# A change to a kernel

A Trainium2 kernel in raw Bass. Each change is traced through the code before it is run; then its result is given, and at the end why.

## The inputs

The reference program's inputs, by name, type and shape:

~~~text
x: float32 [8, 128, 16, 16]
L0_conv_Wq: float32 [128, 128]
L0_conv_bq: float32 [128]
L0_conv_Wk: float32 [128, 128]
L0_conv_bk: float32 [128]
L0_conv_Wv: float32 [128, 128]
L0_conv_bv: float32 [128]
L1_conv_w_in: float32 [256, 128]
L1_conv_b_in: float32 [256]
L1_conv_dw_w: float32 [224, 1, 7, 7]
L1_conv_dw_b: float32 [224]
L1_conv_pw0_w: float32 [64, 32]
L1_conv_pw0_b: float32 [64]
L1_conv_pw1_w: float32 [128, 64]
L1_conv_pw1_b: float32 [128]
L1_conv_w_out: float32 [128, 128]
L1_conv_b_out: float32 [128]
~~~

## The kernel

This version passes the check below.

~~~python
from contextlib import ExitStack
import concourse.bass as bass
from concourse import mybir
F32 = mybir.dt.float32
ALU = mybir.AluOpType
ACT = mybir.ActivationFunctionType
AX_X = mybir.AxisListType.X
C = 128
B, H, W = 8, 16, 16
HW = H * W
NTOK = B * HW
S = 4
GN = 4
K = 7
PAD = K // 2
GC = C // H
PITCH = W + PAD
ROW = 160
BW = B * W
CH = 512
NCH = NTOK // CH
IPC = CH // HW
QUAD = 4
EPS = 1e-5
POOL_CHUNKS = (0, 1)
POOL_RESIDUAL = (2, 3)
ACT_IMAGES = (3, 5, 7)
WARM = (6, 3, 6, 8, 3, 3, 6)
POOL_QUADS = (1, 2)
ACT_QUADS = (3, 4, 5)
COUT = 16
PW0_AFTER = 8
ROWS = IPC * H + (IPC - 1) * PAD
STACK = PAD + (ROWS + 2 * PAD) * PITCH
OFF_BLOCK = -1e30
DIMS = (C // 4, C // 2, C)
DVE_CH = 32
DVE_AT = DIMS[2] - DVE_CH
ACCS = 2
PARTS = ((0, 0, 4, 0, 32), (1, 0, 4, 0, 64), (1, 32, 4, 1, 0), (2, 0, DVE_AT // GC, 1, 32))
GROUPS = [(part, j) for part in PARTS for j in range(part[2])]
G0 = [[part[0] for part, _ in GROUPS].index(s) for s in range(3)]
NGR = [[part[0] for part, _ in GROUPS].count(s) for s in range(3)]
NG = sum(NGR)
NQ = NG // QUAD
EARLY = [("wq", C), ("wk", C), ("wv", C), ("ident", C), ("offmask", C), ("blk", GC),
         ("bq", 1), ("bk", 1), ("bv", 1), ("b_inA", 1), ("b_inB", 1), ("pw0_b", 1), ("pw1_b", 1),
         ("b_out", 1), ("eps", 1), ("dw_b", NG)]
LATE = [("dve_taps", K * K), ("dve_bias", 1), ("w_in", 2 * C), ("pw0", DIMS[1]), ("pw1", C), ("w_out", C)]
def columns(layout):
    at, out = 0, {}
    for name, n in layout:
        out[name] = (at, at + n)
        at += n
    return out, at
E_COL, E_N = columns(EARLY)
L_COL, L_N = columns(LATE)
def build(nc, x, gavg, early, late, taps, out):
    with ExitStack() as ctx:
        def sb(name, shape):
            return ctx.enter_context(nc.sbuf_tensor(name, shape, F32))
        def sem(name):
            return ctx.enter_context(nc.semaphore(name))
        x_sb = sb("x_sb", [C, B, H, W])
        x1 = sb("x1", [C, B, H, W])
        x1n = sb("x1n", [C, B, HW])
        g_sb = sb("g_sb", [C, C])
        e_sb = sb("e_sb", [C, E_N])
        l_sb = sb("l_sb", [C, L_N])
        taps_sb = sb("taps_sb", [C, NG, K, H])
        toep = sb("toep", [C, NG, K, GC, H])
        abcA = sb("abcA", [C, H, ROW])
        abcB = sb("abcB", [C, H, ROW])
        cin = sb("cin", [C, NG, ROW])
        cout = x1n[:, :, :].rearrange("p b n -> p (b n)").rearrange("p (g n) -> p g n", n=BW)
        dw = [sb("dw0", [C, H, BW]),
              x_sb[:, :, :, :].rearrange("p b h w -> p (b h w)").rearrange("p (h n) -> p h n", h=H),
              sb("dw2", [C, H, BW])]
        abcU = sb("abcU", [C, NCH, STACK])
        stack = sb("stack", [C, STACK])
        acc = sb("acc", [C, ACCS, ROWS, W])
        p0 = abcA[:, :, :].rearrange("p h r -> p (h r)")[0:DIMS[1], 0:NTOK].rearrange("p (k h n) -> p k h n", k=NCH, h=H)
        dwU = abcU[:, :, :].rearrange("p k n -> p (k n)")[:, 0:NCH * ROWS * W].rearrange(
            "p (k n) -> p k n", k=NCH)
        staged = sb("staged", [C, 2 * IPC, H, W])
        room = [[t[:, :, :].rearrange("p h n -> p (h n)"), 0] for t in (dw[0], dw[2])]
        def tmp(*shape):
            n = 1
            for d in shape:
                n *= d
            r = next(r for r in room if r[1] + n <= NTOK)
            at, r[1] = r[1], r[1] + n
            names = "abc"[:len(shape)]
            dims = {m: d for m, d in zip(names, shape)}
            return r[0][:, at:at + n].rearrange(f"p ({' '.join(names)}) -> p {' '.join(names)}", **dims)
        st = sb("st", [C, B, 6])
        colsum = tmp(B, H, S)
        sums = tmp(2, B, H)
        pairs = tmp(len(POOL_CHUNKS) * IPC, HW // 2)
        dev = sb("dev", [C, B, 2])
        dev2 = sb("dev2", [C, B, 2])
        vpart = sb("vpart", [C, B, 2])
        std = sb("std", [C, B])
        warm = sb("warm", [C, 3])
        a1 = sb("a1", [C, B])
        b1 = sb("b1", [C, B])
        scaled = tmp(2, B, H)
        normed = tmp(2, B, H)
        q_sb = tmp(C)
        k_sb = tmp(C)
        v_sb = tmp(C)
        score = tmp(C)
        nmax = sb("nmax", [C, 1])
        probs = tmp(C)
        rsum = sb("rsum", [C, 1])
        rinv = sb("rinv", [C, 1])
        pnorm = tmp(C)
        pT = tmp(C)
        o_sb = tmp(B, H)
        mdiff = sb("mdiff", [C, B])
        msum = sb("msum", [C, B])
        m2 = sb("m2", [C, B])
        rcen = tmp(B, H)
        rsq = sb("rsq", [C, B])
        within = sb("within", [C, B])
        vbias = sb("vbias", [C, 1])
        xrow = tmp(B, H)
        yrow = tmp(B, H)
        ysum = sb("ysum", [C, B])
        yd = tmp(B, H)
        yd2 = tmp(B, H)
        yq = sb("yq", [C, B])
        v2 = sb("v2", [C, B])
        std2 = sb("std2", [C, B])
        a2 = sb("a2", [C, B])
        b2 = sb("b2", [C, B])
        bank = [ctx.enter_context(nc.psum_tensor(f"bank{i}", [C, CH], F32)) for i in range(8)]
        conv_bank = [bank[4], bank[5], bank[6]]
        psM, psV = bank[6], bank[7]
        psQ, psK, psVt, psS = bank[0], bank[1], bank[2], bank[3]
        psP, psO = bank[4], bank[0]
        unread = bank[5]
        def ecol(name, rows=C):
            a, b = E_COL[name]
            return e_sb[0:rows, a:b]
        def lcol(name, rows=C):
            a, b = L_COL[name]
            return l_sb[0:rows, a:b]
        x_in = [sem(f"x_in{i}") for i in range(NCH)]
        gavg_in, early_in, late_in = sem("gavg_in"), sem("early_in"), sem("late_in")
        taps_in = [sem(f"taps_in{i}") for i in range(3)]
        pairs_done, colsum_pool = sem("pairs_done"), sem("colsum_pool")
        stats_done, mean_ps, vpart_done, var_ps = sem("stats_done"), sem("mean_ps"), sem("vpart_done"), sem("var_ps")
        std_done, std2_done = sem("std_done"), sem("std2_done")
        normed_done, qk_ps, v_ps, q_done, k_done, v_done = (
            sem("normed_done"), sem("qk_ps"), sem("v_ps"), sem("q_done"), sem("k_done"), sem("v_done"))
        score_ps, score_done, exp_done, pnorm_done = sem("score_ps"), sem("score_done"), sem("exp_done"), sem("pnorm_done")
        pT_ps, pT_done, o_ps = sem("pT_ps"), sem("pT_done"), sem("o_ps")
        ysum_done, mean2_ps, v2_done, var2_ps = sem("ysum_done"), sem("mean2_ps"), sem("v2_done"), sem("var2_ps")
        affine_done, vbias_done = sem("affine_done"), sem("vbias_done")
        x1n_dve, x1n_act = sem("x1n_dve"), sem("x1n_act")
        inA_ps, inB_ps, inA_done, inB_done = sem("inA_ps"), sem("inB_ps"), sem("inA_done"), sem("inB_done")
        toep_dve, toep_pool, toep_act = sem("toep_dve"), sem("toep_pool"), sem("toep_act")
        inU_done, stack_in, tap_step, stack_done, stack_back, moved = (
            sem("inU_done"), sem("stack_in"), sem("tap_step"), sem("stack_done"), sem("stack_back"), sem("moved"))
        p0_done = sem("p0_done")
        o_done, x1_pool, x1_biased, staged_done = sem("o_done"), sem("x1_pool"), sem("x1_biased"), sem("staged_done")
        cin_in = [sem(f"cin_in{g}") for g in range(NG)]
        conv_ps, conv_done = sem("conv_ps"), sem("conv_done")
        dw_in = [sem(f"dw_in{i}") for i in range(3)]
        h0_done, pw0_ps, h1_done, pw1_ps, h2_done, out_ps = (
            sem("h0_done"), sem("pw0_ps"), sem("h1_done"), sem("pw1_ps"), sem("h2_done"), sem("out_ps"))
        y_done = [sem("y_pool"), sem("y_dve")]
        stored = sem("stored")
        dve_step = sem("dve_step")
        pads_done, padsU_done = sem("pads_done"), sem("padsU_done")
        x1n_need = []
        for k in range(NCH):
            upto = range((k + 1) * IPC)
            x1n_need.append((len([b for b in upto if b not in ACT_IMAGES]), len([b for b in upto if b in ACT_IMAGES])))
        def inner(t):
            return t[:, :, PAD:PAD + B * PITCH].rearrange("p h (b s) -> p b h s", s=PITCH)[:, :, :, 0:W]
        def pair(t, k):
            return t[:, :, k * IPC * W:(k + 1) * IPC * W]
        def channels(tile, first, g):
            (_, _, n, _, _), j = GROUPS[g]
            return tile[first + j:first + j + n * (GC - 1) + 1:n, :, :]
        def send_back(queue, g):
            stage, first = GROUPS[g][0][0:2]
            queue.dma_start(channels(dw[stage], first, g), cout[:, g % COUT, :]).then_inc(dw_in[stage], 16)
        def cout_free(eng, g):
            if g >= COUT:
                s = GROUPS[g - COUT][0][0]
                eng.wait_ge(dw_in[s], 16 * NGR[s])
        def toep_ready(q):
            if q in POOL_QUADS:
                return toep_pool, POOL_QUADS.index(q) + 1
            if q in ACT_QUADS:
                return toep_act, ACT_QUADS.index(q) + 1
            return toep_dve, len([i for i in range(q + 1) if i not in POOL_QUADS + ACT_QUADS])
        block = ctx.enter_context(nc.Block())
        @block.sync
        def _(sp):
            for k in range(NCH):
                sp.dma_start(x_sb[:, k * IPC:(k + 1) * IPC, :, :].rearrange("c b h w -> c b (h w)"),
                             x[k * IPC:(k + 1) * IPC].rearrange("b c h w -> c b (h w)")).then_inc(x_in[k], 16)
            sp.dma_start(e_sb[:, :], early).then_inc(early_in, 16)
            for s in range(3):
                sp.dma_start(taps_sb[:, G0[s]:G0[s] + NGR[s]], taps[:, G0[s]:G0[s] + NGR[s]]).then_inc(taps_in[s], 16)
            sp.dma_start(l_sb[:, :], late).then_inc(late_in, 16)
            sp.wait_ge(pads_done, 1)
            for g in range(NG):
                tile, first = GROUPS[g][0][3:5]
                sp.wait_ge((inA_done, inB_done)[tile], NCH)
                sp.dma_start(cin[:, g, :], channels((abcA, abcB)[tile], first, g)).then_inc(cin_in[g], 16)
            sp.wait_ge(stack_done, 1)
            sp.dma_start(dwU[DVE_AT:C], acc[:, 0, :, :].rearrange("p h w -> p (h w)")).then_inc(stack_back, 16)
            for k in range(NCH):
                sp.wait_ge(y_done[k // 2], k % 2 + 1)
                sp.dma_start(out[k * IPC:(k + 1) * IPC].rearrange("b c h w -> c b (h w)"),
                             x1[:, k * IPC:(k + 1) * IPC, :, :].rearrange("c b h w -> c b (h w)")
                             ).then_inc(stored, 16)
            sp.wait_ge(stored, 16 * NCH)
        @block.gpsimd
        def _(pool):
            for k in POOL_CHUNKS:
                im = slice(k * IPC, (k + 1) * IPC)
                pool.wait_ge(x_in[k], 16)
                xs = x_sb[:, im].rearrange("p b h w -> p (b h w)").rearrange("p (n s) -> p n s", s=2)
                nc.gpsimd.tensor_tensor(pairs[:, im], xs[:, :, 0], xs[:, :, 1], ALU.add).then_inc(pairs_done, 1)
                pool.wait_ge(pairs_done, k + 1)
                ps = pairs[:, im].rearrange("p b n -> p (b n)").rearrange("p (n s) -> p n s", s=2)
                nc.gpsimd.tensor_tensor(colsum[:, im].rearrange("p b h v -> p (b h v)"), ps[:, :, 0], ps[:, :, 1],
                                        ALU.add).then_inc(colsum_pool, 1)
            nc.gpsimd.memset(abcA[:, :, :], 0.0)
            nc.gpsimd.memset(abcB[:, :, :], 0.0).then_inc(pads_done, 1)
            pool.wait_ge(early_in, 16)
            def matrices(q, blocks=range(GC)):
                for c in blocks:
                    ins = nc.gpsimd.tensor_scalar(
                        toep[:, q * QUAD:(q + 1) * QUAD, :, c, :], taps_sb[:, q * QUAD:(q + 1) * QUAD],
                        ecol("blk")[:, c:c + 1], 1.0, ALU.mult, ALU.mult)
                    if c == GC - 1:
                        ins.then_inc(toep_pool, 1)
            for q in POOL_QUADS[0:2]:
                if (q + 1) * QUAD > G0[1]:
                    pool.wait_ge(taps_in[1], 16)
                if q != POOL_QUADS[1]:
                    matrices(q)
                    continue
                matrices(q, range(0, 2))
                pool.wait_ge(o_done, 1)
                for k in POOL_RESIDUAL:
                    im = slice(k * IPC, (k + 1) * IPC)
                    nc.gpsimd.tensor_tensor(
                        x1[:, im].rearrange("p b h w -> p (b h) w"), x_sb[:, im].rearrange("p b h w -> p (b h) w"),
                        o_sb[:, im].rearrange("p b h -> p (b h)").unsqueeze(2).to_broadcast([C, IPC * H, W]),
                        ALU.add).then_inc(x1_pool, 1)
                nc.gpsimd.memset(abcU[:, :, :], 0.0).then_inc(padsU_done, 1)
                matrices(q, range(2, GC))
            pool.wait_ge(inU_done, NCH)
            pool.dma_start(stack[:, :], abcU[DVE_AT:C, :, :]).then_inc(stack_in, 16)
            pool.wait_ge(x1n_dve, B - len(ACT_IMAGES))
            pool.wait_ge(x1n_act, len(ACT_IMAGES))
            pool.wait_ge(x1_pool, len(POOL_RESIDUAL))
            for k in range(NCH):
                im = slice(k * IPC, (k + 1) * IPC)
                nc.gpsimd.tensor_scalar(x1[:, im], x1[:, im], ecol("b_out"), 1.0, ALU.add, ALU.mult
                                        ).then_inc(x1_biased, 1)
            for g in range(G0[2]):
                pool.wait_ge(conv_done, g + 1)
                send_back(pool, g)
                if g == G0[1] - 1:
                    pool.wait_ge(dw_in[0], 16 * NGR[0])
                    pool.wait_ge(inA_done, NCH)
                    for k in range(NCH):
                        at = pair(dw[0][0:DIMS[0]], k).rearrange("p h (b w) -> p b h w", w=W)
                        nc.gpsimd.tensor_tensor(at, inner(abcA)[0:DIMS[0], k * IPC:(k + 1) * IPC], at, ALU.mult
                                                ).then_inc(h0_done, 1)
            pool.wait_ge(dw_in[1], 16 * NGR[1])
            for k in range(NCH):
                pool.wait_ge(p0_done, k + 1)
                at = pair(dw[1][0:DIMS[1]], k)
                nc.gpsimd.tensor_tensor(at, p0[:, k], at, ALU.mult).then_inc(h1_done, 1)
            pool.wait_ge(x1_biased, NCH)
            for k in range(2):
                im = slice(k * IPC, (k + 1) * IPC)
                pool.wait_ge(staged_done, k + 1)
                nc.gpsimd.tensor_tensor(x1[:, im], x1[:, im], staged[:, im], ALU.add).then_inc(y_done[0], 1)
        @block.scalar
        def _(act):
            act.dma_start(g_sb[:, :], gavg).then_inc(gavg_in, 16)
            act.wait_ge(gavg_in, 16)
            nc.scalar.activation(warm[:, 0:1], g_sb[:, 0:1], ACT.Sqrt)
            act.wait_ge(early_in, 16)
            act.wait_ge(var_ps, 1)
            nc.scalar.activation(std[:, :], psV[:, 0:B], ACT.Sqrt, bias=ecol("eps")).then_inc(std_done, 1)
            nc.scalar.activation(warm[:, 1:2], g_sb[:, 0:1], ACT.Exp)
            act.wait_ge(qk_ps, 1)
            nc.scalar.activation(q_sb[:, :], psQ[:, 0:C], ACT.Identity, bias=ecol("bq")).then_inc(q_done, 1)
            act.wait_ge(qk_ps, 2)
            nc.scalar.activation(k_sb[:, :], psK[:, 0:C], ACT.Identity, bias=ecol("bk")).then_inc(k_done, 1)
            act.wait_ge(v_ps, 1)
            nc.scalar.copy(v_sb[:, :], psVt[:, 0:C]).then_inc(v_done, 1)
            act.wait_ge(score_done, 1)
            nc.scalar.activation(probs[:, :], score[:, :], ACT.Exp, bias=nmax[:, :], accum_out=rsum[:, :]
                                 ).then_inc(exp_done, 1)
            nc.scalar.activation(warm[:, 2:3], g_sb[:, 0:1], ACT.Sqrt)
            act.wait_ge(taps_in[2], 16)
            def matrices(q, c):
                ins = nc.scalar.activation(toep[:, q * QUAD:(q + 1) * QUAD, :, c, :],
                                           taps_sb[:, q * QUAD:(q + 1) * QUAD], ACT.Copy,
                                           scale=ecol("blk")[:, c:c + 1])
                if c == GC - 1:
                    ins.then_inc(toep_act, 1)
            for c in range(GC):
                matrices(ACT_QUADS[0], c)
            act.wait_ge(var2_ps, 1)
            nc.scalar.activation(std2[:, :], psV[:, 0:B], ACT.Sqrt, bias=ecol("eps"), scale=8.0 / (GN * HW)
                                 ).then_inc(std2_done, 1)
            act.wait_ge(affine_done, 1)
            for b in ACT_IMAGES:
                if b // IPC in POOL_RESIDUAL:
                    act.wait_ge(x1_pool, len(POOL_RESIDUAL))
                nc.scalar.activation(x1n[:, b, :], x1[:, b, :, :].rearrange("p h w -> p (h w)"), ACT.Identity,
                                     bias=b2[:, b:b + 1], scale=a2[:, b:b + 1]).then_inc(x1n_act, 1)
            act.wait_ge(pads_done, 1)
            for k in range(NCH):
                act.wait_ge(inA_ps, k + 1)
                nc.scalar.activation(inner(abcA)[0:DVE_AT, k * IPC:(k + 1) * IPC],
                                     bank[k][0:DVE_AT, :].rearrange("p (b h w) -> p b h w", b=IPC, h=H),
                                     ACT.Identity, bias=ecol("b_inA", DVE_AT)).then_inc(inA_done, 1)
            for k in range(NCH):
                act.wait_ge(inB_ps, k + 1)
                nc.scalar.activation(inner(abcB)[:, k * IPC:(k + 1) * IPC],
                                     bank[4 + k][:, :].rearrange("p (b h w) -> p b h w", b=IPC, h=H),
                                     ACT.Identity, bias=ecol("b_inB")).then_inc(inB_done, 1)
            act.wait_ge(inB_ps, NCH)
            for g in range(NG):
                cout_free(act, g)
                act.wait_ge(conv_ps, g + 1)
                nc.scalar.activation(cout[:, g % COUT, :], conv_bank[g % 3][:, 0:BW], ACT.Identity,
                                     bias=ecol("dw_b")[:, g:g + 1]).then_inc(conv_done, 1)
                if g >= G0[2]:
                    act.wait_ge(conv_done, g + 1)
                    send_back(act, g)
                if g < 2 * GC:
                    matrices(ACT_QUADS[1 + g // GC], g % GC)
                k = g - PW0_AFTER - 2
                if 0 <= k < NCH:
                    act.wait_ge(pw0_ps, k + 1)
                    nc.scalar.activation(p0[:, k], bank[k][0:DIMS[1], :].rearrange("p (h n) -> p h n", h=H),
                                         ACT.Identity, bias=ecol("pw0_b", DIMS[1])).then_inc(p0_done, 1)
            for k in range(2):
                act.wait_ge(out_ps, k + 1)
                nc.scalar.copy(staged[:, k * IPC:(k + 1) * IPC],
                               bank[4 + k][:, :].rearrange("p (h b w) -> p b h w", h=H, b=IPC)
                               ).then_inc(staged_done, 1)
        @block.vector
        def _(dve):
            steps = [0]
            def link(ins):
                steps[0] += 1
                ins.then_inc(dve_step, 1)
                dve.wait_ge(dve_step, steps[0])
            def matrices(q, blocks=range(GC)):
                s = max(i for i in range(3) if G0[i] <= q * QUAD)
                dve.wait_ge(taps_in[s], 16)
                for c in blocks:
                    ins = nc.vector.tensor_scalar(
                        toep[:, q * QUAD:(q + 1) * QUAD, :, c, :], taps_sb[:, q * QUAD:(q + 1) * QUAD],
                        ecol("blk")[:, c:c + 1], None, ALU.mult)
                    if c == GC - 1:
                        ins.then_inc(toep_dve, 1)
            for k in range(NCH):
                dve.wait_ge(x_in[k], 16)
                for b in range(k * IPC, (k + 1) * IPC):
                    nc.vector.bn_stats(st[:, b, :], x_sb[:, b, :, :].rearrange("p h w -> p (h w)")
                                       ).then_inc(stats_done, 1)
            def column_sums(k):
                im = slice(k * IPC, (k + 1) * IPC)
                return nc.vector.tensor_reduce(
                    colsum[:, im], x_sb[:, im].rearrange("p b h (v s) -> p b h v s", s=S), AX_X, ALU.add)
            column_sums(2)
            dve.wait_ge(stats_done, B)
            dve.wait_ge(mean_ps, 1)
            link(nc.vector.tensor_tensor(dev[:, :, :], st[:, :, 1:6:3],
                                         psM[:, 0:B].unsqueeze(2).to_broadcast([C, B, 2]), ALU.subtract))
            link(nc.vector.tensor_tensor(dev2[:, :, :], dev[:, :, :], dev[:, :, :], ALU.mult))
            nc.vector.scalar_tensor_tensor(vpart[:, :, :], st[:, :, 2:6:3], 2.0 / HW, dev2[:, :, :],
                                           ALU.mult, ALU.add).then_inc(vpart_done, 1)
            link(column_sums(3))
            dve.wait_ge(colsum_pool, len(POOL_CHUNKS))
            link(nc.vector.tensor_reduce(
                sums[:, 0, :, :], colsum[:, :, :, :].rearrange("p b (u s) v -> p (b u) v s", s=S), AX_X, ALU.add))
            dve.wait_ge(std_done, 1)
            link(nc.vector.reciprocal(a1[:, :], std[:, :]))
            nc.vector.scalar_tensor_tensor(b1[:, :], psM[:, 0:B], -1.0, a1[:, :], ALU.mult, ALU.mult)
            def normalise(half):
                link(nc.vector.tensor_tensor(scaled[:, half, :, :], sums[:, half, :, :],
                                             a1[:, :].unsqueeze(2).to_broadcast([C, B, H]), ALU.mult))
                nc.vector.scalar_tensor_tensor(normed[:, half, :, :], scaled[:, half, :, :], 1.0 / H,
                                               b1[:, :].unsqueeze(2).to_broadcast([C, B, H]),
                                               ALU.mult, ALU.add).then_inc(normed_done, 1)
            normalise(0)
            link(nc.vector.tensor_reduce(sums[:, 1, :, :], colsum[:, :, :, :], AX_X, ALU.add))
            normalise(1)
            dve.wait_ge(early_in, 16)
            link(nc.vector.tensor_tensor(mdiff[:, :], st[:, :, 1], st[:, :, 4], ALU.subtract))
            nc.vector.tensor_tensor(msum[:, :], st[:, :, 1], st[:, :, 4], ALU.add)
            nc.vector.tensor_tensor(m2[:, :], st[:, :, 2], st[:, :, 5], ALU.add)
            nc.vector.tensor_scalar(vbias[:, :], ecol("bv"), float(W), None, ALU.mult).then_inc(vbias_done, 1)
            link(nc.vector.tensor_tensor(mdiff[:, :], mdiff[:, :], mdiff[:, :], ALU.mult))
            link(nc.vector.scalar_tensor_tensor(rcen[:, :, :], msum[:, :].unsqueeze(2).to_broadcast([C, B, H]),
                                                -W / 2.0, sums[:, 1, :, :], ALU.mult, ALU.add))
            dve.wait_ge(score_ps, 1)
            link(nc.vector.scalar_tensor_tensor(score[:, :], psS[:, 0:C], float(C) ** -0.5, ecol("offmask"),
                                                ALU.mult, ALU.add))
            nc.vector.tensor_reduce(nmax[:, :], score[:, :], AX_X, ALU.max, negate=True).then_inc(score_done, 1)
            link(nc.vector.scalar_tensor_tensor(m2[:, :], mdiff[:, :], HW / 4.0, m2[:, :], ALU.mult, ALU.add))
            link(nc.vector.tensor_tensor(rcen[:, :, :], rcen[:, :, :], rcen[:, :, :], ALU.mult))
            link(nc.vector.tensor_reduce(rsq[:, :], rcen[:, :, :], AX_X, ALU.add))
            link(nc.vector.scalar_tensor_tensor(within[:, :], rsq[:, :], -1.0 / W, m2[:, :], ALU.mult, ALU.add))
            nc.vector.tensor_scalar(within[:, :], within[:, :], 0.0, None, ALU.max)
            dve.wait_ge(vbias_done, 1)
            nc.vector.tensor_scalar(xrow[:, :, :], sums[:, 1, :, :], 1.0 / W, vbias[:, :], ALU.mult, ALU.add)
            dve.wait_ge(exp_done, 1)
            link(nc.vector.reciprocal(rinv[:, :], rsum[:, :]))
            nc.vector.tensor_scalar(pnorm[:, :], probs[:, :], rinv[:, :], None, ALU.mult).then_inc(pnorm_done, 1)
            dve.wait_ge(pT_ps, 1)
            nc.vector.tensor_copy(pT[:, :], psP[:, 0:C]).then_inc(pT_done, 1)
            dve.wait_ge(o_ps, 1)
            link(nc.vector.scalar_tensor_tensor(yrow[:, :, :].rearrange("p b h -> p (b h)"), psO[:, 0:C], float(W),
                                                xrow[:, :, :].rearrange("p b h -> p (b h)"), ALU.mult, ALU.add))
            nc.vector.tensor_reduce(ysum[:, :], yrow[:, :, :], AX_X, ALU.add).then_inc(ysum_done, 1)
            nc.vector.tensor_scalar(o_sb[:, :, :].rearrange("p b h -> p (b h)"), psO[:, 0:C], ecol("bv"),
                                    float(W), ALU.add, ALU.mult).then_inc(o_done, 1)
            dve.wait_ge(o_done, 1)
            def residual(k):
                im = slice(k * IPC, (k + 1) * IPC)
                return nc.vector.tensor_tensor(
                    x1[:, im].rearrange("p b h w -> p (b h) w"), x_sb[:, im].rearrange("p b h w -> p (b h) w"),
                    o_sb[:, im].rearrange("p b h -> p (b h)").unsqueeze(2).to_broadcast([C, IPC * H, W]), ALU.add)
            residual(0)
            dve.wait_ge(mean2_ps, 1)
            link(nc.vector.scalar_tensor_tensor(yd[:, :, :], psM[:, 0:B].unsqueeze(2).to_broadcast([C, B, H]),
                                                -8.0 / (GN * H), yrow[:, :, :], ALU.mult, ALU.add))
            link(nc.vector.tensor_tensor(yd2[:, :, :], yd[:, :, :], yd[:, :, :], ALU.mult))
            link(nc.vector.tensor_reduce(yq[:, :], yd2[:, :, :], AX_X, ALU.add))
            nc.vector.scalar_tensor_tensor(v2[:, :], yq[:, :], float(W), within[:, :], ALU.mult, ALU.add
                                           ).then_inc(v2_done, 1)
            link(residual(1))
            dve.wait_ge(std2_done, 1)
            link(nc.vector.reciprocal(a2[:, :], std2[:, :]))
            ins = nc.vector.scalar_tensor_tensor(b2[:, :], psM[:, 0:B], -8.0 / (GN * H), a2[:, :],
                                                 ALU.mult, ALU.mult)
            ins.then_inc(affine_done, 1)
            dve.wait_ge(affine_done, 1)
            for b in range(B):
                if b == POOL_RESIDUAL[0] * IPC:
                    dve.wait_ge(x1_pool, len(POOL_RESIDUAL))
                if b not in ACT_IMAGES:
                    nc.vector.tensor_scalar(x1n[:, b, :], x1[:, b, :, :].rearrange("p h w -> p (h w)"),
                                            a2[:, b:b + 1], b2[:, b:b + 1], ALU.mult, ALU.add
                                            ).then_inc(x1n_dve, 1)
            dve.wait_ge(padsU_done, 1)
            for k in range(NCH):
                dve.wait_ge(inA_ps, k + 1)
                at = abcU[DVE_AT:C, k, PAD + PAD * PITCH:PAD + PAD * PITCH + W]
                at = bass.AP(at.tensor, at.offset, [at.ap[0], [(H + PAD) * PITCH, IPC], [PITCH, H], [1, W]])
                nc.vector.tensor_scalar(at, bank[k][DVE_AT:C, :].rearrange("p (b h w) -> p b h w", b=IPC, h=H),
                                        ecol("b_inA")[DVE_AT:C], None, ALU.add).then_inc(inU_done, 1)
                if k in (0, 2):
                    matrices(0, range(k // 2, k // 2 + 1))
            matrices(0, range(2, GC))
            dve.wait_ge(late_in, 16)
            dve.wait_ge(stack_in, 16)
            for n in range(K * K):
                at = stack[:, n // K * PITCH + n % K:n // K * PITCH + n % K + 1]
                src = bass.AP(at.tensor, at.offset, [at.ap[0], [PITCH, ROWS], [1, W]])
                dst = acc[:, n % ACCS, :, :]
                tap = lcol("dve_taps")[:, n:n + 1]
                if n == 0:
                    ins = nc.vector.tensor_scalar(dst, src, tap, lcol("dve_bias"), ALU.mult, ALU.add)
                elif n < ACCS:
                    ins = nc.vector.tensor_scalar(dst, src, tap, None, ALU.mult)
                else:
                    if (n - ACCS) % (ACCS - 1) == 0:
                        dve.wait_ge(tap_step, n - 1)
                    ins = nc.vector.scalar_tensor_tensor(dst, src, tap, dst, ALU.mult, ALU.add)
                ins.then_inc(tap_step, 1)
            dve.wait_ge(tap_step, K * K)
            for n in range(1, ACCS):
                ins = nc.vector.tensor_tensor(acc[:, 0, :, :], acc[:, 0, :, :], acc[:, n, :, :], ALU.add)
                if n < ACCS - 1:
                    link(ins)
            ins.then_inc(stack_done, 1)
            dve.wait_ge(stack_back, 16)
            for k in range(NCH):
                at = dwU[DVE_AT:C, k, 0:W]
                nc.vector.tensor_copy(
                    pair(dw[2][DVE_AT:C], k).rearrange("p h (b w) -> p b h w", w=W),
                    bass.AP(at.tensor, at.offset, [at.ap[0], [(H + PAD) * W, IPC], [W, H], [1, W]])
                    ).then_inc(moved, 1)
            dve.wait_ge(dw_in[2], 16 * NGR[2])
            dve.wait_ge(moved, NCH)
            for k in range(NCH):
                dve.wait_ge(pw1_ps, k + 1)
                nc.vector.scalar_tensor_tensor(
                    pair(dw[2], k), bank[k][:, :].rearrange("p (h n) -> p h n", h=H), ecol("pw1_b"),
                    pair(dw[2], k), ALU.add, ALU.mult).then_inc(h2_done, 1)
            dve.wait_ge(x1_biased, NCH)
            for k in range(2, NCH):
                im = slice(k * IPC, (k + 1) * IPC)
                dve.wait_ge(out_ps, k + 1)
                nc.vector.tensor_tensor(x1[:, im], x1[:, im],
                                        bank[4 + k][:, :].rearrange("p (h b w) -> p b h w", h=H, b=IPC), ALU.add
                                        ).then_inc(y_done[1], 1)
        @block.tensor
        def _(pe):
            mm = nc.tensor.matmul
            gavg = g_sb[:, :]
            def keep_warm(n):
                for _ in range(n):
                    mm(unread[:, 0:C], gavg, gavg, start=True, stop=True)
            pe.wait_ge(gavg_in, 16)
            keep_warm(WARM[0])
            pe.wait_ge(stats_done, B)
            mm(psM[:, 0:B], gavg, st[:, :, 1], start=True, stop=False)
            mm(psM[:, 0:B], gavg, st[:, :, 4], start=False, stop=True).then_inc(mean_ps, 1)
            keep_warm(WARM[1])
            pe.wait_ge(vpart_done, 1)
            mm(psV[:, 0:B], gavg, vpart[:, :, 0], start=True, stop=False)
            mm(psV[:, 0:B], gavg, vpart[:, :, 1], start=False, stop=True).then_inc(var_ps, 1)
            keep_warm(WARM[2])
            pe.wait_ge(early_in, 16)
            pe.wait_ge(normed_done, 1)
            mm(psQ[:, 0:C], ecol("wq"), normed[:, 0, :, :], start=True, stop=True).then_inc(qk_ps, 1)
            mm(psK[:, 0:C], ecol("wk"), normed[:, 0, :, :], start=True, stop=True).then_inc(qk_ps, 1)
            pe.wait_ge(normed_done, 2)
            mm(psVt[:, 0:C], normed[:, 1, :, :], ecol("wv"), start=True, stop=True).then_inc(v_ps, 1)
            pe.wait_ge(q_done, 1)
            pe.wait_ge(k_done, 1)
            mm(psS[:, 0:C], q_sb[:, :], k_sb[:, :], start=True, stop=True).then_inc(score_ps, 1)
            keep_warm(WARM[3])
            pe.wait_ge(pnorm_done, 1)
            nc.tensor.transpose(psP[:, 0:C], pnorm[:, :], ecol("ident")).then_inc(pT_ps, 1)
            pe.wait_ge(pT_done, 1)
            pe.wait_ge(v_done, 1)
            mm(psO[:, 0:C], v_sb[:, :], pT[:, :], start=True, stop=True).then_inc(o_ps, 1)
            keep_warm(WARM[4])
            pe.wait_ge(ysum_done, 1)
            mm(psM[:, 0:B], gavg, ysum[:, :], start=True, stop=True).then_inc(mean2_ps, 1)
            keep_warm(WARM[5])
            pe.wait_ge(v2_done, 1)
            mm(psV[:, 0:B], gavg, v2[:, :], start=True, stop=True).then_inc(var2_ps, 1)
            keep_warm(WARM[6])
            pe.wait_ge(late_in, 16)
            for k in range(NCH):
                pe.wait_ge(x1n_dve, x1n_need[k][0])
                if x1n_need[k][1]:
                    pe.wait_ge(x1n_act, x1n_need[k][1])
                mm(bank[k][:, :], lcol("w_in")[:, 0:C], x1n[:, k * IPC:(k + 1) * IPC, :], start=True, stop=True
                   ).then_inc(inA_ps, 1)
            for k in range(NCH):
                mm(bank[4 + k][:, :], lcol("w_in")[:, C:2 * C], x1n[:, k * IPC:(k + 1) * IPC, :],
                   start=True, stop=True).then_inc(inB_ps, 1)
            for g in range(NG):
                pe.wait_ge(cin_in[g], 16)
                if g % QUAD == 0:
                    pe.wait_ge(*toep_ready(g // QUAD))
                if g < 3:
                    pe.wait_ge(inB_done, g + 1)
                else:
                    pe.wait_ge(conv_done, g - 2)
                for kx in range(K):
                    rows = cin[:, g, 0:ROW - ROW % PITCH].rearrange("p (b s) -> p b s", s=PITCH)
                    src = bass.AP(rows.tensor, rows.offset + kx, [rows.ap[0], [PITCH, B], [1, W]])
                    last = mm(conv_bank[g % 3][:, 0:BW], toep[:, g, kx, :, :], src,
                              start=(kx == 0), stop=(kx == K - 1))
                last.then_inc(conv_ps, 1)
                if g == PW0_AFTER:
                    for k in range(NCH):
                        pe.wait_ge(h0_done, k + 1)
                        mm(bank[k][0:DIMS[1], :], lcol("pw0", DIMS[0]), pair(dw[0], k)[0:DIMS[0]], start=True, stop=True
                           ).then_inc(pw0_ps, 1)
            for k in range(NCH):
                pe.wait_ge(h1_done, k + 1)
                mm(bank[k][:, :], lcol("pw1", DIMS[1]), pair(dw[1], k)[0:DIMS[1]], start=True, stop=True
                   ).then_inc(pw1_ps, 1)
            pe.wait_ge(conv_done, NG)
            for k in range(NCH):
                pe.wait_ge(h2_done, k + 1)
                mm(bank[4 + k][:, :], lcol("w_out"), pair(dw[2], k), start=True, stop=True).then_inc(out_ps, 1)
def kernel(**inputs):
    import numpy as np
    import concourse.bacc as bacc
    from concourse.bass_utils import run_bass_kernel_spmd
    a = {k: np.ascontiguousarray(v) for k, v in inputs.items()}
    L0 = {k[8:]: v for k, v in a.items() if k.startswith("L0_conv_")}
    L1 = {k[8:]: v for k, v in a.items() if k.startswith("L1_conv_")}
    p = np.arange(C)
    same_group = (p[:, None] // GN == p[None, :] // GN)
    same_image = (p[:, None] // H == p[None, :] // H)
    early = np.zeros((C, E_N), np.float32)
    late = np.zeros((C, L_N), np.float32)
    def put(pack, cols, name, block):
        lo, hi = cols[name]
        pack[:block.shape[0], lo:lo + block.shape[1]] = block
    gavg = np.where(same_group, np.float32(1 / 8), np.float32(0))
    put(early, E_COL, "eps", np.full((C, 1), EPS, np.float32))
    put(early, E_COL, "ident", np.eye(C, dtype=np.float32))
    put(early, E_COL, "offmask", np.where(same_image, np.float32(0), np.float32(OFF_BLOCK)))
    put(early, E_COL, "blk", (p[:, None] // H == np.arange(GC)[None, :]).astype(np.float32))
    in_order = np.concatenate([np.arange(0, DVE_AT), np.arange(2 * C - DVE_CH, 2 * C),
                               np.arange(DVE_AT, 2 * C - DVE_CH)])
    w_in, b_in = L1["w_in"][in_order], L1["b_in"][in_order]
    for name, w in (("wq", L0["Wq"]), ("wk", L0["Wk"]), ("wv", L0["Wv"])):
        put(early, E_COL, name, w.T)
    for name, v in (("bq", L0["bq"]), ("bk", L0["bk"]), ("bv", L0["bv"]), ("b_inA", b_in[:C]),
                    ("b_inB", b_in[C:]), ("pw0_b", L1["pw0_b"]), ("pw1_b", L1["pw1_b"]),
                    ("b_out", L1["b_out"])):
        put(early, E_COL, name, v[:, None])
    for name, w in (("w_in", w_in), ("pw0", L1["pw0_w"]), ("pw1", L1["pw1_w"]), ("w_out", L1["w_out"])):
        put(late, L_COL, name, w.T)
    lo = E_COL["dw_b"][0]
    taps = np.zeros((GC, H, NG, K, H), np.float32)
    for g, ((stage, first, n, _, _), j) in enumerate(GROUPS):
        chan = sum(DIMS[:stage]) + first + j + n * np.arange(GC)
        early[:, lo + g] = np.repeat(L1["dw_b"][chan], H)
        for row_out in range(H):
            for row_in in range(max(0, row_out - PAD), min(H, row_out + PAD + 1)):
                taps[:, row_in, g, :, row_out] = L1["dw_w"][chan, 0, row_in - row_out + PAD, :]
    taps = taps.reshape(C, NG, K, H)
    first = sum(DIMS[:2]) + DVE_AT
    put(late, L_COL, "dve_taps", np.repeat(L1["dw_w"][first:first + DVE_CH, 0].reshape(DVE_CH, K * K), NCH, axis=0))
    put(late, L_COL, "dve_bias", np.repeat(L1["dw_b"][first:first + DVE_CH, None], NCH, axis=0))
    arrays = {"x": a["x"], "gavg": gavg, "early": early, "late": late, "taps": taps}
    nc = bacc.Bacc("TRN2", target_bir_lowering=False, num_devices=1)
    args = [nc.dram_tensor(f"in_{n}", v.shape, F32, kind="ExternalInput").ap() for n, v in arrays.items()]
    out = nc.dram_tensor("out_0", (B, C, H, W), F32, kind="ExternalOutput").ap()
    build(nc, *args, out)
    r = run_bass_kernel_spmd(nc, [{f"in_{n}": v for n, v in arrays.items()}], core_ids=[0])
    return r.results[0]["out_0"]
~~~

## The check

Each version is built for the chip and then run in the instruction-level simulator with its race detector on. The run must end, and the outputs must be finite and agree with the reference within bounds. A version can fail by a data race, a semaphore race, a deadlock, NaN or inf, wrong values, a read of memory that it has not written, or a refusal by the build. The simulator fills memory that was never written with NaN and refuses most reads of bytes that still belong to an earlier tile.

## Change 1, to the kernel above

~~~diff
--- before.py
+++ after.py
@@ -23,8 +23,8 @@
 QUAD = 4
 EPS = 1e-5
 POOL_CHUNKS = (0, 1)
-POOL_RESIDUAL = (2, 3)
-ACT_IMAGES = (3, 5, 7)
+POOL_RESIDUAL = (1, 2, 3)
+ACT_IMAGES = (1, 3, 6)
 WARM = (6, 3, 6, 8, 3, 3, 6)
 POOL_QUADS = (1, 2)
 ACT_QUADS = (3, 4, 5)
@@ -188,6 +188,13 @@
         def send_back(queue, g):
             stage, first = GROUPS[g][0][0:2]
             queue.dma_start(channels(dw[stage], first, g), cout[:, g % COUT, :]).then_inc(dw_in[stage], 16)
+        def pw0_out(k):
+            return bank[k][k % 2 * DIMS[1]:(k % 2 + 1) * DIMS[1], :]
+        def image(t, b):
+            return t[:, :, b * W:(b + 1) * W]
+        def last_out(b):
+            i, at = ((4 + b // IPC, b % IPC * HW) if b < B // 2 else ((6, 7, 0, 1)[b - B // 2], 0))
+            return bank[i][:, at:at + HW].rearrange("p (h w) -> p h w", h=H)
         def cout_free(eng, g):
             if g >= COUT:
                 s = GROUPS[g - COUT][0][0]
@@ -213,14 +220,16 @@
                 tile, first = GROUPS[g][0][3:5]
                 sp.wait_ge((inA_done, inB_done)[tile], NCH)
                 sp.dma_start(cin[:, g, :], channels((abcA, abcB)[tile], first, g)).then_inc(cin_in[g], 16)
+                if g == 1:
+                    sp.wait_ge(inU_done, NCH)
+                    sp.dma_start(stack[:, :], abcU[DVE_AT:C, :, :]).then_inc(stack_in, 16)
             sp.wait_ge(stack_done, 1)
             sp.dma_start(dwU[DVE_AT:C], acc[:, 0, :, :].rearrange("p h w -> p (h w)")).then_inc(stack_back, 16)
-            for k in range(NCH):
-                sp.wait_ge(y_done[k // 2], k % 2 + 1)
-                sp.dma_start(out[k * IPC:(k + 1) * IPC].rearrange("b c h w -> c b (h w)"),
-                             x1[:, k * IPC:(k + 1) * IPC, :, :].rearrange("c b h w -> c b (h w)")
-                             ).then_inc(stored, 16)
-            sp.wait_ge(stored, 16 * NCH)
+            for first, end, done, n in [(0, 2, 0, 1), (2, 4, 0, 2), (4, 6, 1, 2), (6, 7, 1, 3), (7, 8, 1, 4)]:
+                sp.wait_ge(y_done[done], n)
+                sp.dma_start(out[first:end].rearrange("b c h w -> c b (h w)"),
+                             x1[:, first:end].rearrange("c b h w -> c b (h w)")).then_inc(stored, 16)
+            sp.wait_ge(stored, 16 * 5)
         @block.gpsimd
         def _(pool):
             for k in POOL_CHUNKS:
@@ -258,8 +267,6 @@
                         ALU.add).then_inc(x1_pool, 1)
                 nc.gpsimd.memset(abcU[:, :, :], 0.0).then_inc(padsU_done, 1)
                 matrices(q, range(2, GC))
-            pool.wait_ge(inU_done, NCH)
-            pool.dma_start(stack[:, :], abcU[DVE_AT:C, :, :]).then_inc(stack_in, 16)
             pool.wait_ge(x1n_dve, B - len(ACT_IMAGES))
             pool.wait_ge(x1n_act, len(ACT_IMAGES))
             pool.wait_ge(x1_pool, len(POOL_RESIDUAL))
@@ -321,7 +328,7 @@
             act.wait_ge(affine_done, 1)
             for b in ACT_IMAGES:
                 if b // IPC in POOL_RESIDUAL:
-                    act.wait_ge(x1_pool, len(POOL_RESIDUAL))
+                    act.wait_ge(x1_pool, POOL_RESIDUAL.index(b // IPC) + 1)
                 nc.scalar.activation(x1n[:, b, :], x1[:, b, :, :].rearrange("p h w -> p (h w)"), ACT.Identity,
                                      bias=b2[:, b:b + 1], scale=a2[:, b:b + 1]).then_inc(x1n_act, 1)
             act.wait_ge(pads_done, 1)
@@ -349,12 +356,11 @@
                 k = g - PW0_AFTER - 2
                 if 0 <= k < NCH:
                     act.wait_ge(pw0_ps, k + 1)
-                    nc.scalar.activation(p0[:, k], bank[k][0:DIMS[1], :].rearrange("p (h n) -> p h n", h=H),
+                    nc.scalar.activation(p0[:, k], pw0_out(k).rearrange("p (h n) -> p h n", h=H),
                                          ACT.Identity, bias=ecol("pw0_b", DIMS[1])).then_inc(p0_done, 1)
             for k in range(2):
-                act.wait_ge(out_ps, k + 1)
-                nc.scalar.copy(staged[:, k * IPC:(k + 1) * IPC],
-                               bank[4 + k][:, :].rearrange("p (h b w) -> p b h w", h=H, b=IPC)
+                act.wait_ge(out_ps, (k + 1) * IPC)
+                nc.scalar.copy(staged[:, k * IPC:(k + 1) * IPC].rearrange("p b h w -> p (b h w)"), bank[4 + k][:, :]
                                ).then_inc(staged_done, 1)
         @block.vector
         def _(dve):
@@ -419,16 +425,16 @@
             nc.vector.tensor_reduce(nmax[:, :], score[:, :], AX_X, ALU.max, negate=True).then_inc(score_done, 1)
             link(nc.vector.scalar_tensor_tensor(m2[:, :], mdiff[:, :], HW / 4.0, m2[:, :], ALU.mult, ALU.add))
             link(nc.vector.tensor_tensor(rcen[:, :, :], rcen[:, :, :], rcen[:, :, :], ALU.mult))
-            link(nc.vector.tensor_reduce(rsq[:, :], rcen[:, :, :], AX_X, ALU.add))
-            link(nc.vector.scalar_tensor_tensor(within[:, :], rsq[:, :], -1.0 / W, m2[:, :], ALU.mult, ALU.add))
-            nc.vector.tensor_scalar(within[:, :], within[:, :], 0.0, None, ALU.max)
-            dve.wait_ge(vbias_done, 1)
-            nc.vector.tensor_scalar(xrow[:, :, :], sums[:, 1, :, :], 1.0 / W, vbias[:, :], ALU.mult, ALU.add)
             dve.wait_ge(exp_done, 1)
             link(nc.vector.reciprocal(rinv[:, :], rsum[:, :]))
             nc.vector.tensor_scalar(pnorm[:, :], probs[:, :], rinv[:, :], None, ALU.mult).then_inc(pnorm_done, 1)
+            nc.vector.tensor_reduce(rsq[:, :], rcen[:, :, :], AX_X, ALU.add)
+            dve.wait_ge(vbias_done, 1)
+            link(nc.vector.tensor_scalar(xrow[:, :, :], sums[:, 1, :, :], 1.0 / W, vbias[:, :], ALU.mult, ALU.add))
             dve.wait_ge(pT_ps, 1)
             nc.vector.tensor_copy(pT[:, :], psP[:, 0:C]).then_inc(pT_done, 1)
+            link(nc.vector.scalar_tensor_tensor(within[:, :], rsq[:, :], -1.0 / W, m2[:, :], ALU.mult, ALU.add))
+            nc.vector.tensor_scalar(within[:, :], within[:, :], 0.0, None, ALU.max)
             dve.wait_ge(o_ps, 1)
             link(nc.vector.scalar_tensor_tensor(yrow[:, :, :].rearrange("p b h -> p (b h)"), psO[:, 0:C], float(W),
                                                 xrow[:, :, :].rearrange("p b h -> p (b h)"), ALU.mult, ALU.add))
@@ -441,7 +447,6 @@
                 return nc.vector.tensor_tensor(
                     x1[:, im].rearrange("p b h w -> p (b h) w"), x_sb[:, im].rearrange("p b h w -> p (b h) w"),
                     o_sb[:, im].rearrange("p b h -> p (b h)").unsqueeze(2).to_broadcast([C, IPC * H, W]), ALU.add)
-            residual(0)
             dve.wait_ge(mean2_ps, 1)
             link(nc.vector.scalar_tensor_tensor(yd[:, :, :], psM[:, 0:B].unsqueeze(2).to_broadcast([C, B, H]),
                                                 -8.0 / (GN * H), yrow[:, :, :], ALU.mult, ALU.add))
@@ -449,7 +454,7 @@
             link(nc.vector.tensor_reduce(yq[:, :], yd2[:, :, :], AX_X, ALU.add))
             nc.vector.scalar_tensor_tensor(v2[:, :], yq[:, :], float(W), within[:, :], ALU.mult, ALU.add
                                            ).then_inc(v2_done, 1)
-            link(residual(1))
+            link(residual(0))
             dve.wait_ge(std2_done, 1)
             link(nc.vector.reciprocal(a2[:, :], std2[:, :]))
             ins = nc.vector.scalar_tensor_tensor(b2[:, :], psM[:, 0:B], -8.0 / (GN * H), a2[:, :],
@@ -457,8 +462,8 @@
             ins.then_inc(affine_done, 1)
             dve.wait_ge(affine_done, 1)
             for b in range(B):
-                if b == POOL_RESIDUAL[0] * IPC:
-                    dve.wait_ge(x1_pool, len(POOL_RESIDUAL))
+                if b // IPC in POOL_RESIDUAL:
+                    dve.wait_ge(x1_pool, POOL_RESIDUAL.index(b // IPC) + 1)
                 if b not in ACT_IMAGES:
                     nc.vector.tensor_scalar(x1n[:, b, :], x1[:, b, :, :].rearrange("p h w -> p (h w)"),
                                             a2[:, b:b + 1], b2[:, b:b + 1], ALU.mult, ALU.add
@@ -504,18 +509,15 @@
                     ).then_inc(moved, 1)
             dve.wait_ge(dw_in[2], 16 * NGR[2])
             dve.wait_ge(moved, NCH)
-            for k in range(NCH):
-                dve.wait_ge(pw1_ps, k + 1)
+            for b in range(B):
+                dve.wait_ge(pw1_ps, b // IPC + 1)
                 nc.vector.scalar_tensor_tensor(
-                    pair(dw[2], k), bank[k][:, :].rearrange("p (h n) -> p h n", h=H), ecol("pw1_b"),
-                    pair(dw[2], k), ALU.add, ALU.mult).then_inc(h2_done, 1)
+                    image(dw[2], b), image(bank[b // IPC][:, :].rearrange("p (h n) -> p h n", h=H), b % IPC),
+                    ecol("pw1_b"), image(dw[2], b), ALU.add, ALU.mult).then_inc(h2_done, 1)
             dve.wait_ge(x1_biased, NCH)
-            for k in range(2, NCH):
-                im = slice(k * IPC, (k + 1) * IPC)
-                dve.wait_ge(out_ps, k + 1)
-                nc.vector.tensor_tensor(x1[:, im], x1[:, im],
-                                        bank[4 + k][:, :].rearrange("p (h b w) -> p b h w", h=H, b=IPC), ALU.add
-                                        ).then_inc(y_done[1], 1)
+            for b in range(B // 2, B):
+                dve.wait_ge(out_ps, b + 1)
+                nc.vector.tensor_tensor(x1[:, b], x1[:, b], last_out(b), ALU.add).then_inc(y_done[1], 1)
         @block.tensor
         def _(pe):
             mm = nc.tensor.matmul
@@ -582,16 +584,16 @@
                 if g == PW0_AFTER:
                     for k in range(NCH):
                         pe.wait_ge(h0_done, k + 1)
-                        mm(bank[k][0:DIMS[1], :], lcol("pw0", DIMS[0]), pair(dw[0], k)[0:DIMS[0]], start=True, stop=True
+                        mm(pw0_out(k), lcol("pw0", DIMS[0]), pair(dw[0], k)[0:DIMS[0]], start=True, stop=True
                            ).then_inc(pw0_ps, 1)
             for k in range(NCH):
                 pe.wait_ge(h1_done, k + 1)
                 mm(bank[k][:, :], lcol("pw1", DIMS[1]), pair(dw[1], k)[0:DIMS[1]], start=True, stop=True
                    ).then_inc(pw1_ps, 1)
             pe.wait_ge(conv_done, NG)
-            for k in range(NCH):
-                pe.wait_ge(h2_done, k + 1)
-                mm(bank[4 + k][:, :], lcol("w_out"), pair(dw[2], k), start=True, stop=True).then_inc(out_ps, 1)
+            for b in range(B):
+                pe.wait_ge(h2_done, b + 1)
+                mm(last_out(b), lcol("w_out"), image(dw[2], b), start=True, stop=True).then_inc(out_ps, 1)
 def kernel(**inputs):
     import numpy as np
     import concourse.bacc as bacc
~~~

### Trace

**Step 1. The hunks in order.**
- Constants: `POOL_RESIDUAL` becomes (1, 2, 3) and `ACT_IMAGES` (1, 3, 6).
- Helpers: `pw0_out(k)` gives PSUM partitions 0:64 or 64:128 of `bank[k]`; `image` gives a 16-column slice; `last_out(b)` gives 256 columns in banks 4, 5, 6, 7, 0, 1.
- SP: the `stack` load moves here after `cin` g=1, with `wait_ge(inU_done, NCH)`. Five stores replace four.
- Pool: that wait and load disappear.
- ACT: partial `x1_pool` waits, `pw0_out` as the `p0` source, flat `staged` copies.
- DVE: `rsq`, `within`, `xrow` move; `residual(0)` moves and `residual(1)` goes to Pool; partial `x1_pool` waits; h2 and final adds run per image.
- PE: pw0 goes to `pw0_out`; the last matmuls run per image.

**Step 2. Residual and x1n.** Does every `x1` reader follow its writer? Pool writes chunks 1, 2, 3 and raises `x1_pool` to 1, 2, 3, from one engine. ACT b=1 is chunk 0, which is not in `POOL_RESIDUAL`. It relies on `affine_done`, which comes after `link(residual(0))`, whose completion was awaited. ACT b=3 waits 1; b=6 waits 3. DVE takes 0, 2, 4, 5, 7: b=2 waits 1, b=4 and b=5 wait 2, b=7 waits 3. `index(b // IPC) + 1` matches Pool's order each time.

**Step 3. Counts for PE.** `x1n_need` becomes (1,1), (2,2), (4,2), (5,3). ACT's order 1, 3, 6 and DVE's order agree with these. Pool later waits 5, 3 and `x1_pool` 3 before biasing, so no reader of unbiased `x1` is left. Pool's residual follows `o_done`, which DVE raises after waiting on every `x_in`, so `x_sb` is loaded.

**Step 4. DVE reordering.** `rsq` is now unlinked: is it complete when `within` reads it? Between them stands `link(... xrow ...)`, a later DVE instruction whose completion is awaited. The engine is strict FIFO, and `msum` is covered the same way by `link(mdiff)`. `rcen` was linked before `rsq` read it. `within` is linked before its in-place max. That max is unlinked, but `link(... yrow ...)` and several more links precede `v2`. `xrow` is linked before `yrow`, and `vbias_done` was raised long before its wait. ACT, PE and DVE alternate over `exp_done`, `pnorm_done`, `pT_ps`, `pT_done`, `o_ps` without any moved instruction needing a later signal.

**Step 5. The stack load on SP.** Could the new wait close a cycle? SP stops after `cin` g=0 and g=1 until `inU_done` is 4. DVE needs `padsU_done`, `inA_ps` and `taps_in[0]`. Pool's pads need `o_done` and `taps_in[1]`, issued earlier by SP. None needs `cin` g=2. ACT's conv loop and PE stall at g=2 until then, and DVE does not wait on them. Source [32, 4, 782] and destination [128, 782] mirror the `stack_back` split already on SP; there is no cast, and plain copies are legal on either DGE. `stack_in` reaches 16 before DVE reads.

**Step 6. What the removed Pool wait protected.** Pool's `inU_done` wait used to put `h0_done`, and hence pw0, after DVE's reads of `bank[k][96:128]`. The new pw0 for k=1 and k=3 writes partitions 64:128 of banks 1 and 3, overlapping exactly those reads. Is the pair still ordered? DVE raises `inU_done` to 4, SP waits for it after g=1, then issues `cin` g=2, and PE executes `pe.wait_ge(cin_in[2], 16)` before g=2. Pw0 is issued after g=8. The path holds. ACT's reads of 0:96 are covered by `inA_done`, on which SP waited too.

**Step 7. Legality of pw0_out.** K=32, M=64, output start partition 64: this is column tile 64, one of 0/32/64/96, as the Trainium skill's TensorE page allows, with the row tile at 0. ACT reads 64 PSUM partitions from 64 and writes `p0` at SBUF 0:64 with a 64-row bias at 0. The Trainium skill's VectorE page names a refusal only for differing SBUF inputs of certain Vector instructions; for ScalarE it does not say that starts must agree. Input and output starts are quadrant aligned with equal counts. A small build risk stays open.

**Step 8. p0 overwriting abcA.** At g=10 ACT has seen `conv_ps` 11, which follows all pw0 and so all `h0_done`. Pool's reads and the tile-0 `cin` reads are finished. Pw1 k waits `h1_done`, after `p0_done` k+1, so bank k has been read.

**Step 9. h2 per image.** b=0 reads bank 0 columns (h, 0:16), b=1 (h, 16:32), b=7 bank 3 second half; `dw[2]` columns b*16. Pw1 output order is (h, b, w), so values match. `pw1_ps` waits 1,1,2,2,...,4,4. `h2_done` reaches 8.

**Step 10. Last matmuls.** b=0: bank 4 at 0; b=1: bank 4 at 256; b=3: bank 5 at 256; b=4: bank 6; b=5: bank 7; b=6: bank 0; b=7: bank 1. Does the second `start=True` in bank 4 damage b=0? The PSUM page of the Trainium skill says only bits are cleared, not data, and nothing accumulates afterwards. ACT reads bank 4 only after `out_ps` 2 and bank 5 after 4, while PE is on other banks. Bank 0 is overwritten after `h2_done` 7, past DVE's b=0,1 reads; bank 1 after 8, past b=2,3. DVE's possible concurrent h2 read at b=7 is bank 3. Banks 4 to 6 are free by `conv_done` NG; bank 7's `inB` read precedes those on ACT.

**Step 11. Outputs.** Bank 4 flat is (b, h, w), matching `staged`. DVE adds b=4..7 from `last_out(b)` in (h, w), with one PSUM input, raising `y_done[1]` to 4. SP waits (1), (2) on Pool and 2, 3, 4 on DVE for images 0:2, 2:4, 4:6, 6, 7. Five DMAs give 80, which is `16 * 5`.

**Step 12. Weighing.** No unordered pair, cycle or layout mismatch was found. The riskiest access is pw0 writing partitions 96:128 of banks 1 and 3, closed by SP's `wait_ge(inU_done, NCH)` ahead of `cin` g=2. What remains is the partition-shifted activation and two write groups per bank. The forecast is a pass.

Verdict before the run: it passes the check (chance of passing: 88 in 100).

### Result

The version passed the check.

## Why change 1 passed

A near version failed with a data race:

~~~text
PsumBankConflict: PSUM bank conflict (core 0): DVE READ(bank6) and the earlier PE WRITE(bank6) both use PSUM bank 6, partitions 0-31, and nothing orders them: the earlier instruction is PE instruction #237 and engine DVE is only synchronized with PE instructions through #236.
Prior Instruction I-956 :  PE Matmult wait:S[h2_done]>=6 out=[dt.float32@bank6_set+256:[[512, 128], [1, 256]]] in=[dt.float32@dw2_set+80:[[2048, 128], [128, 16], [1, 16]], dt.float32@l_sb_set+498:[[626, 128], [1, 128]]] start_tensor_calc=True stop_tensor_calc=True tile_size=(128, 128) tile_position=(0, 0)  update:S[out_ps]++1
[cut]
~~~

From that version to this one:

~~~diff
--- before.py
+++ after.py
@@ -194,5 +194,6 @@
             return t[:, :, b * W:(b + 1) * W]
         def last_out(b):
-            return bank[4 + b // IPC][:, b % IPC * HW:(b % IPC + 1) * HW].rearrange("p (h w) -> p h w", h=H)
+            i, at = ((4 + b // IPC, b % IPC * HW) if b < B // 2 else ((6, 7, 0, 1)[b - B // 2], 0))
+            return bank[i][:, at:at + HW].rearrange("p (h w) -> p h w", h=H)
         def cout_free(eng, g):
             if g >= COUT:
~~~

The tightest place is the tail, where DVE adds images 4 to 7 straight from PSUM while PE still writes the following image. DVE waits only `out_ps, b + 1`, so nothing orders its read of image b against PE's matmul for b + 1.

In the near version `bank[4 + b // IPC]` puts images 4 and 5 in bank 6, at columns 0 and 256. The message names the PE write at `bank6_set+256` with `h2_done` >= 6, which is b=5. The unordered DVE READ is the add for b=4, ordered only through PE #236: the only other late DVE read of bank 6, the add for b=5, waits for `out_ps` 6, which that PE write itself raises.

The line that keeps this version right is `(6, 7, 0, 1)[b - B // 2]`: images 4, 5, 6, 7 get banks 6, 7, 0, 1, so no later write meets an outstanding read.

Reusing banks 0 and 1 is safe. PE writes them after `h2_done` 7 and 8, and DVE's reads of those banks for h2 are b=0,1 and b=2,3.

Images 0 to 3 still share banks 4 and 5. ACT reads each bank only after both of its images are written, by `act.wait_ge(out_ps, (k + 1) * IPC)`.

The deciding rule, from the message and the PSUM skill page, is that two engines conflict on a bank and quadrant even at disjoint columns.

On a chip. No chip run of this version is shown, and a pass in the simulator leaves that open.

The trace in hindsight. The forecast was right. Step 10 lists the right banks and clears the ACT reads and the h2 reads, but never sets DVE's final add of image b against PE's write of b + 1. That is the near version's race, so the decisive closure is missing.

Step 5 is false: "ACT's conv loop and PE stall at g=2 until then". PE already stops at g=0 on `toep_ready(0)`, that is `toep_dve` 1, which DVE raises after all four `inU_done` instructions. This is also a second order for step 6's bank 1 and 3 overlap, so step 12's `cin` g=2 path is valid but not the only closure.

The pass settles, for the builder and simulator, the doubts about the partition-shifted activation and two write groups per bank.

To carry over. When a matmul drain is split into smaller pieces with one wait each, compare the reader's bank for piece b with the writer's bank for piece b + 1. Disjoint columns of one PSUM bank do not separate two engines.
